# A change to a kernel

A Trainium2 kernel in Tile for eight cores. Each change is traced through the code before it is run; then its result is given, and at the end why.

## The inputs

From the reference program:

~~~python
kernel_name = 'mk_recurrent_d1_jaxref_r8_3ba1ff'
~~~

The reference program's inputs, by name, type and shape, before any split over the cores:

~~~text
L0_attn_hidden_states: bfloat16 [16, 256, 128]
L0_attn_w_dec_attn: bfloat16 [128, 128]
L0_attn_w_out: bfloat16 [128, 256]
L0_attn_b_out: bfloat16 [128]
L0_ffn_wqkv: bfloat16 [2, 128, 1536]
L0_ffn_q_scale: bfloat16 [2, 64]
L0_ffn_k_scale: bfloat16 [2, 64]
L0_ffn_wo: bfloat16 [2, 512, 128]
L0_ffn_ln_g: bfloat16 [2, 128]
L0_ffn_ln_b: bfloat16 [2, 128]
L0_ffn_w1: bfloat16 [2, 128, 682]
L0_ffn_b1: bfloat16 [2, 682]
L0_ffn_w2: bfloat16 [2, 341, 128]
L0_ffn_b2: bfloat16 [2, 128]
~~~

## The kernel

This version passes the check below. Parts that the changes do not touch are left out, as marked.

~~~python
from contextlib import ExitStack
# ... lines 2 to 7 stand in the diff
AF = mybir.ActivationFunctionType
ALU = mybir.AluOpType
AX = mybir.AxisListType
ET = mybir.EngineType
# ... lines 12 to 17 stand in the diff
    return {"L0_attn_hidden_states": (("core_a", "core_b", "hbm"), None, None)}
def _consts():
    c = {}
    c["eye"] = np.eye(128, dtype=np.float32)
    selr = np.zeros((128, 4, 128), np.float32)
    for g in range(4):
        for q in range(128):
            selr[32 * g + 8 * (q // 32), g, q] = 1.0
    c["selr"] = selr.reshape(128, 512)
    t = np.arange(256, dtype=np.float64)
    hi = np.arange(0, 64, 2, dtype=np.float64)
    inv = 1.0 / 10000.0 ** (hi / 64)
    fr = t[:, None] * inv[None]
    base = (hi + 0.4 * 64) / (1.4 * 64)
    sc = base[None] ** ((t - 128) / 32.0)[:, None]
    tb = np.stack([np.cos(fr) * sc, np.sin(fr) * sc, np.cos(fr) / sc, np.sin(fr) / sc], 0)
    tb = tb.transpose(2, 0, 1)
    c["rope"] = np.tile(tb, (4, 1, 1)).reshape(128, 1024).astype(np.float32)
    p = np.arange(128)
    c["blk"] = (p[:, None] // 32 == np.arange(32)[None, :] // 8).astype(np.float32)
    c["avg"] = np.full((128, 128), 1.0 / 128, np.float32)
    c["cen"] = c["eye"] - 1.0 / 128
    d1 = np.where(p[None] < p[:, None], 0.0, NEG)
    d0 = d1.copy()
    d0[0, 0] = 0.0
    c["decm"] = np.concatenate([d0, d1], 1).astype(np.float32)
    mm = np.zeros((128, 256), np.float32)
    for col in range(256):
        w, i = col // 64, col % 64
        for j in range(128):
            if w == 2:
                kt = 128 + j if j < 64 else j
            else:
                kt = 128 * (w // 2) + j
            qt = 64 * w + i
            ok = 0 <= qt - kt <= 64 and not (w == 0 and j >= 64)
            mm[j, col] = 0.0 if ok else NEG
    c["mm"] = mm
    band = np.full((64, 128), NEG, np.float32)
    for i in range(64):
        band[i, i:64] = 0.0
        band[i, 64 : 64 + i + 1] = 0.0
    ms = np.zeros((128, 2, 128), np.float32)
    for u in range(2):
        for par in range(2):
            b = band.copy()
            if u == 0 and par == 0:
                b[:, :64] = NEG
            ms[64 * par : 64 * par + 64, u] = b
    c["masks"] = ms.reshape(128, 256)
    lm = np.zeros((128, 8, 128), np.float32)
    for h in range(8):
        lm[:64, h] = band
        lm[64 + h, h] = -1.0
        lm[72, h, :64] = NEG
    c["lm"] = lm.reshape(128, 1024)
    mg = np.zeros((128, 256), np.float32)
    for w in range(4):
        mg[:64, 64 * w : 64 * w + 64] = np.eye(64)
    mg[72, :64] = 1.0
    c["maug"] = mg
    c["swap"] = np.roll(c["eye"], 64, 0)
    return c
class Ps:
    def __init__(self, kind):
        self.kind, self.users, self.slot, self.left = kind, [], None, 0
class Op:
    def __init__(self, alts, deps, ps, tbl, release):
        self.alts, self.deps, self.ps, self.tbl, self.release = alts, deps, ps, tbl, release
class Graph:
    def __init__(self):
        self.ops = []
    def op(self, eng, cost, fn, deps=(), ps=(), tbl=None, release=0.0, alts=()):
        al = [(eng, cost, fn, [])] + [(a + ([],))[:4] if len(a) == 3 else a for a in alts]
        o = Op(al, [d for d in deps if d is not None], list(ps), tbl, release)
        o.id = len(self.ops)
        for p in o.ps:
            p.users.append(o)
            p.id = p.users[0].id * 4 + o.ps.index(p) if len(p.users) == 1 else p.id
        self.ops.append(o)
        return o
def build(E):
# ... lines 100 to 164 left out
        E.DVE.tensor_copy(out=E.vtq[:], in_=sm(p)[:, 0:8])
        E.DVE.tensor_scalar(out=E.vtqn[:], in0=sm(p)[:, 0:8], scalar1=-1.0, scalar2=None, op0=ALU.mult)
# ... lines 167 to 172 left out
        E.DVE.tensor_copy(out=E.vtl[:], in_=sm(p)[:, 0:6])
        E.DVE.tensor_copy(out=E.lnbb[:], in_=E.vtl[:, 2:4])
    o_vt = op("DVE", 0.2, f, [t], [p])
    tabs, perm, b1c_o = [], [], []
    for l in range(2):
        tl = []
        for qk in range(2):
            tq = []
            for a in range(2):
                col = 4 * qk + 2 * l
                def f(l=l, qk=qk, a=a, col=col):
                    E.DVE.tensor_scalar(
                        out=E.ctab[l][:, qk, a, :], in0=E.rope[:, 2 * qk, :],
                        scalar1=E.vtq[:, col + a : col + a + 1], scalar2=None, op0=ALU.mult,
                    )
                def f2(l=l, qk=qk, a=a, col=col):
                    E.ACT.activation(out=E.ctab[l][:, qk, a, :], in_=E.rope[:, 2 * qk, :], func=AF.Copy,
                                     scale=E.vtq[:, col + a : col + a + 1])
                tq.append(op("DVE", 0.196, f, [o_vtq], release=5.5, alts=[("ACT", 0.31, f2)]))
                def f(l=l, qk=qk, a=a, col=col):
                    E.DVE.tensor_scalar(
                        out=E.stab[l][:, qk, a, :], in0=E.rope[:, 2 * qk + 1, :],
                        scalar1=E.vtq[:, col + 1 - a : col + 2 - a], scalar2=(-1.0 if a == 0 else 1.0),
                        op0=ALU.mult, op1=ALU.mult,
                    )
                def f2(l=l, qk=qk, a=a, col=col):
                    sc = E.vtq if a else E.vtqn
                    E.ACT.activation(out=E.stab[l][:, qk, a, :], in_=E.rope[:, 2 * qk + 1, :], func=AF.Copy,
                                     scale=sc[:, col + 1 - a : col + 2 - a])
# ... lines 202 to 260 left out
        E.POOL.tensor_copy(out=E.wdf[:], in_=E.wdec[:])
        E.POOL.tensor_copy(out=E.woh[:], in_=E.wout[:])
# ... lines 263 to 269 left out
        E.DVE.tensor_copy(out=E.wT[:].rearrange("p a b -> p (a b)"), in_=sm(p, FH)[:, 0:256])
# ... lines 271 to 360 left out
    for s in range(2):
        hs_o = hs0[s]
        for l in range(2):
# ... lines 364 to 522 left out
            for hi in range(2):
# ... lines 524 to 536 left out
                def f(s=s, l=l, hi=hi, p=p):
                    ov = big(p)[:, :, 0:260].rearrange("p u (h d) -> p u h d", h=4)
                    rec = E.recs[:, s, l, hi].rearrange("p (u h) -> p u h", u=2)
                    E.DVE.reciprocal(out=rec, in_=ov[:, :, :, 64])
                    E.DVE.tensor_tensor(
                        out=E.on[s][:, :, hi].rearrange("p u (h d) -> p u h d", h=4), in0=ov[:, :, :, 0:64],
# ... lines 543 to 603 left out
            pg, pa = PB(), PB()
# ... lines 605 to 610 left out
            ta = op("PE", 0.64, lambda s=s, l=l, p=pa: ffn_mm(s, l, 0, p), [o_hn], [pa])
            hgo = []
            for c in range(3):
# ... lines 614 to 618 left out
                def f(s=s, l=l, c=c, p=pa):
# ... lines 620 to 624 left out
                hgo.append(op("DVE", 0.396, f, [t, ta, b1c_o[l]], [pa]))
# ... lines 626 to 647 left out
            else:
# ... lines 649 to 675 left out
                def f(s=s, p=p):
                    E.DVE.scalar_tensor_tensor(out=E.gu[s][:], in0=sm(p)[:, 0:256], scalar=0.5, in1=E.gw[s][:],
                                               op0=ALU.mult, op1=ALU.mult)
                    E.DVE.tensor_tensor(out=E.mine[s][:, 0:256], in0=E.gu[s][:], in1=E.xtok[:, s, :], op=ALU.add)
# ... lines 680 to 688 left out
    def f():
        E.DVE.tensor_tensor(
            out=E.fl[:], in0=E.flga[:], in1=E.thr[:].rearrange("p s k -> p (s k)").unsqueeze(1).broadcast_to([128, 8, 8]),
            op=ALU.is_le,
        )
        E.DVE.tensor_reduce(out=E.fm[:], in_=E.fl[:].rearrange("p r k -> p (r k)"), axis=AX.X, op=ALU.min)
# ... lines 695 to 701 left out
        E.DVE.tensor_copy(out=E.fi[:], in_=sm(p)[0:1, 0:1])
# ... lines 703 to 706 left out
def slow_path(tc, E, consts, outs_view):
    nc = tc.nc
    ACT, DVE, POOL, PE, SP = E.ACT, E.DVE, E.POOL, E.PE, E.SP
    with ExitStack() as es:
# ... lines 711 to 718 left out
        cbs = cst.tile([128, consts["n"]], BF, name="scb")
        SP.dma_start(out=cbs[:], in_=consts["cb"][:, :])
# ... lines 721 to 724 left out
        maug.append(cst.tile([128, 256], BF, name="smaug"))
# ... lines 726 to 739 left out
        def shift(dst, src):
            DVE.tensor_copy(out=dst[0:64, :], in_=src[0:64, :])
            DVE.tensor_copy(out=dst[64:128, 1:256], in_=src[64:128, 0:255])
        def attention(l, s, x):
            shift(hsA[s], x)
            qk = wk.tile([128, 2, 2, 2, 256], FH, name="sqk")
            sq = wk.tile([128, 4, 2, 256], BF, name="ssq")
# ... lines 747 to 781 left out
            rb = [wk.tile([128, 256], BF, name=f"srb{k}") for k in range(2)]
# ... lines 783 to 801 left out
            m = wk.tile([128, 2, 8], BF, name="sm_")
# ... lines 803 to 840 left out
            rec = wk.tile([128, 2, 2, 4], F32, name="srec")
            for u in range(2):
                pb = psbig()
                for hi in range(2):
                    for hh in range(4):
                        for par in range(2):
                            w, h = 2 * u + par, 4 * hi + hh
                            V = val[s] if par else vst[s]
                            PE.matmul(pb[64 * par : 64 * par + 64, hi, 65 * hh : 65 * hh + 65],
                                      lhsT=pT[:, hh, hi, 64 * w : 64 * w + 64], rhs=V[:, u, h, :],
                                      start=True, stop=True, **kw)
                ov = pb[:, :, 0:260].rearrange("p x (h d) -> p x h d", h=4)
                DVE.reciprocal(out=rec[:, u], in_=ov[:, :, :, 64])
                DVE.tensor_tensor(out=on[:, u].rearrange("p (x h d) -> p x h d", x=2, h=4), in0=ov[:, :, :, 0:64],
                                  in1=rec[:, u].unsqueeze(3).broadcast_to([128, 2, 4, 64]), op=ALU.mult)
            po = pssm(FH)
            pov = po[:].rearrange("p (c t) -> p c t", c=4)
            for u in range(2):
                for c in range(4):
                    PE.transpose(pov[:, c, 128 * u : 128 * u + 128], on[:, u, 128 * c : 128 * c + 128], E.eye)
            oT = wk.tile([128, 4, 256], FH, name="soT")
            DVE.tensor_copy(out=oT[:], in_=pov)
            pw = pssm()
            for c in range(4):
                PE.matmul(pw[:, 0:256], lhsT=E.wo[l][:, c, :], rhs=oT[:, c, :], start=(c == 0), stop=(c == 3))
            x1 = wk.tile([128, 256], F32, name="sx1")
            DVE.tensor_tensor(out=x1[:], in0=pw[:, 0:256], in1=x[:], op=ALU.add)
            return x1
        def feedforward(l, s, x1):
            shift(hsA[s], x1)
            pc = pssm()
            PE.matmul(pc[:, 0:256], lhsT=E.H("cen"), rhs=hsA[s][:], start=True, stop=True)
            s2 = wk.tile([128, 256], BF, name="ss2")
            ACT.activation(out=s2[:], in_=pc[:, 0:256], func=AF.Square)
            pvv = pssm()
            PE.matmul(pvv[:, 0:256], lhsT=E.B("avg"), rhs=s2[:], start=True, stop=True)
            rst = wk.tile([128, 256], F32, name="srst")
            ACT.activation(out=rst[:], in_=pvv[:, 0:256], func=AF.Ln, bias=E.epsv[:, 0:1])
            ACT.activation(out=rst[:], in_=rst[:], func=AF.Exp, scale=-0.5)
            hn = wk.tile([128, 256], FH, name="shn")
            DVE.scalar_tensor_tensor(out=hn[:], in0=pc[:, 0:256], scalar=E.vtl[:, l : l + 1], in1=rst[:],
                                     op0=ALU.mult, op1=ALU.mult)
            pbs = []
            for a in (1, 0):
                pbf = psbig()[:].rearrange("p b t -> p (b t)")
                for c in range(3):
                    PE.matmul(pbf[0:114, 256 * c : 256 * c + 256], lhsT=E.w1[l][:, a, 114 * c : 114 * c + 114],
                              rhs=hn[:], start=(c != 1), stop=True, **kw)
                pbs.append(pbf)
            ACT.preload_act_table_set(GELUSET)
            gl = wk.tile([114, 3, 256], FH, name="sgl")
            hg = wk.tile([114, 3, 256], FH, name="shg")
            for c in range(3):
                sl = slice(256 * c, 256 * c + 256)
                ACT.activation(out=gl[:, c], in_=pbs[0][0:114, sl], func=AF.Gelu, bias=E.b1c[:, l, 1, c : c + 1])
                DVE.scalar_tensor_tensor(out=hg[:, c], in0=pbs[1][0:114, sl], scalar=E.b1c[:, l, 0, c : c + 1],
                                         in1=gl[:, c], op0=ALU.add, op1=ALU.mult)
            return hg
        for s in range(2):
            x = E.xT[s]
            for l in range(2):
                ACT.preload_act_table_set(EXPSET)
                x1 = attention(l, s, x)
                hg = feedforward(l, s, x1)
                pw = pssm()
                if l == 0:
                    for c in range(3):
                        PE.matmul(pw[:, 0:256], lhsT=E.w2[l][:, c, :], rhs=hg[:, c, :], start=(c == 0), stop=(c == 2))
                    x = wk.tile([128, 256], F32, name="sx2")
                    DVE.scalar_tensor_tensor(out=x[:], in0=pw[:, 0:256], scalar=E.vtl[:, 4:5], in1=x1[:],
                                             op0=ALU.add, op1=ALU.add)
                    continue
                for u in range(2):
                    o = pw[:, 128 * u : 128 * u + 128]
                    for c in range(3):
                        PE.matmul(o, lhsT=hg[:, c, u:256:2], rhs=E.w2[1][:, c, :], start=(c == 0), stop=False, **kw)
                    PE.matmul(o, lhsT=x1[:, u:256:2], rhs=E.eyef[:], start=False, stop=False, **kw)
                    PE.matmul(o, lhsT=E.onesrow[:, 0:128], rhs=E.brow[:, 1, :], start=False, stop=True, **kw)
                th = wk.tile([128, 256], F32, name="sth")
                ACT.activation(out=th[:], in_=pw[:, 0:256], func=AF.Tanh, scale=0.5)
                DVE.scalar_tensor_tensor(out=th[:], in0=th[:], scalar=1.0, in1=E.sts[s][:], op0=ALU.add, op1=ALU.mult)
                DVE.scalar_tensor_tensor(out=th[:], in0=pw[:, 0:256], scalar=0.5, in1=th[:], op0=ALU.mult, op1=ALU.mult)
                DVE.tensor_tensor(out=E.mine[s][:, 0:256], in0=th[:], in1=E.xtok[:, s, :], op=ALU.add)
        with tc.collective(replica_groups=[list(range(8))], shared_outs=[e[:] for e in E.every], sems=1) as col:
            for s in range(2):
                col.remote_dma_broadcast_einops(E.every[s][:], E.mine[s][:], remote_sem=col.sems[0], repeat="R p f -> S p R f")
            col.wait_inc(col.sems[0], 32, acquire=[e[:] for e in E.every])
        for s in range(2):
            SP.dma_start(out=outs_view[:, s], in_=E.every[s][:])
SLOTS = {"big": 3, "sm": 2}
ORDER = [
    (0, 0), (6, 0), (1, 0), (7, 0), (2, 0), ('warm', 8, 'big', 0), (3, 0), (8, 0), (25, 0), (5, 1), (12, 0), (26,
    1), (45, 0), (4, 1), (13, 0), (14, 0), ('warm', 1, 'big', 0), (89, 0), (23, 0), (32, 1), (20, 0), (9, 0), (18,
    1), (17, 0), (86, 0), (24, 0), (19, 1), (22, 0), (92, 0), (41, 0), (21, 0), (90, 0), (10, 0), (11, 0), (87, 0),
    ('warm', 3, 'big', 2), (219, 0), (91, 2), (213, 0), (110, 1), (109, 0), (93, 0), (220, 0), (88, 2), ('warm', 2,
    'big', 0), (94, 0), (214, 1), (95, 0), (98, 0), (99, 1), (106, 1), (15, 0), (216, 0), (16, 0), (100, 0), (42,
    0), (215, 2), (221, 0), (97, 1), (222, 0), (43, 1), (111, 0), (217, 0), ('warm', 2, 'big', 1), (103, 0), (49,
    0), (46, 0), (29, 0), (113, 0), (37, 1), (104, 0), (233, 1), (218, 2), (47, 0), (101, 0), (112, 0), (48, 1),
    (54, 0), (102, 0), (105, 0), (117, 0), (55, 0), (225, 0), (107, 0), (232, 1), (119, 0), (56, 0), (226, 0), (118,
    0), (108, 0), (227, 0), (71, 0), (96, 1), (57, 0), (114, 0), (59, 0), (72, 0), (38, 0), (124, 0), (237, 0), (58,
    0), (73, 0), (236, 1), (60, 0), (125, 0), (116, 0), (115, 0), (33, 0), (228, 0), (74, 0), (76, 0), (120, 0),
    (229, 0), (234, 0), (75, 0), (238, 1), (230, 0), (121, 0), (77, 0), (240, 0), (231, 0), (235, 0), (36, 0), (223,
    0), (122, 0), (126, 0), (241, 0), (123, 1), (44, 0), (127, 1), (128, 0), (224, 0), (243, 0), (239, 0), (69, 0),
    (129, 0), (242, 0), (70, 0), (78, 0), (52, 0), (131, 1), (244, 0), (130, 1), (53, 0), (61, 0), (245, 0), (79,
    0), (132, 0), (247, 0), (80, 0), (133, 0), (34, 0), (246, 0), (50, 0), (35, 0), (134, 0), (51, 0), (135, 0),
    (248, 0), ('warm', 1, 'big', 2), (27, 0), (251, 0), (28, 0), (136, 0), (249, 0), (252, 0), (137, 0), (250, 0),
    (62, 0), (63, 0), (253, 0), (255, 0), (254, 1), (81, 0), (139, 0), (256, 0), (82, 1), (143, 0), (64, 0), (258,
    1), (138, 0), (65, 1), (257, 1), (141, 0), (140, 0), (259, 0), (66, 0), (144, 0), (260, 0), (142, 0), (261, 0),
    (67, 1), ('warm', 1, 'big', 2), (145, 0), (147, 0), (262, 0), (146, 0), ('warm', 3, 'big', 2), (151, 0), (263,
    0), (148, 0), (152, 1), (264, 0), (39, 0), (68, 0), (149, 0), (153, 2), (30, 0), (270, 0), ('warm', 2, 'sm', 0),
    (265, 0), (40, 0), (150, 2), (172, 1), (268, 0), (154, 0), (31, 1), (271, 0), (160, 0), (266, 0), (269, 0),
    (161, 1), (267, 0), (155, 0), (168, 0), ('warm', 3, 'big', 1), (272, 0), (167, 1), (156, 0), (274, 0), (273, 0),
    (162, 0), (157, 1), ('warm', 2, 'big', 1), (278, 0), (171, 0), (158, 0), (279, 0), (165, 0), (159, 1), (275, 0),
    (169, 1), (173, 0), (281, 0), (166, 0), (280, 2), (276, 0), ('warm', 1, 'big', 2), (163, 0), (174, 0), (175, 0),
    (164, 0), (277, 2), (299, 1), (282, 0), (179, 0), (295, 0), (287, 0), (180, 0), (283, 0), (288, 0), (181, 0),
    (170, 0), (289, 0), (298, 1), ('warm', 2, 'big', 0), (186, 0), (294, 0), (176, 0), (187, 0), (290, 0), (178, 0),
    (296, 0), (291, 0), (302, 0), (177, 0), (300, 1), (297, 0), (284, 0), (182, 0), (292, 0), (183, 0), (303, 0),
    (293, 0), (188, 0), (305, 0), (286, 1), (285, 0), (184, 0), (301, 0), (304, 0), (189, 1), ('warm', 2, 'big', 2),
    (306, 0), (185, 1), (309, 0), (308, 0), (190, 0), (310, 0), (191, 0), (307, 0), (313, 0), (192, 1), (83, 0),
    (193, 1), (314, 0), (311, 0), (84, 1), (312, 0), (212, 0), ('warm', 1, 'big', 0), (315, 0), (339, 0), (340, 0),
    (317, 0), (316, 1), (194, 0), (318, 0), (195, 0), (196, 0), (319, 0), (197, 0), (320, 0), ('warm', 3, 'big', 0),
    (321, 0), (322, 0), (198, 0), ('warm', 2, 'big', 0), (323, 0), (199, 0), (324, 0), (207, 0), (325, 0), (341, 0),
    ('warm', 3, 'big', 2), (326, 0), (342, 0), (200, 0), (201, 0), (203, 0), (202, 0), (205, 0), (204, 0), (332, 0),
    (327, 0), (206, 0), (328, 0), (343, 0), (330, 0), (333, 0), (208, 0), (85, 0), (329, 0), (334, 0), (209, 0),
    (331, 0), (210, 0), ('warm', 1, 'big', 1), (335, 0), (211, 0), (336, 0), (344, 0), (337, 0), (338, 0), (345, 0)
]
PSLOT = {
    12: 0, 36: 0, 52: 1, 60: 1, 108: 1, 156: 1, 168: 0, 184: 1, 200: 1, 208: 1, 216: 1, 224: 1, 248: 0, 256: 1, 264:
    1, 276: 1, 284: 0, 292: 0, 316: 1, 324: 1, 332: 1, 344: 1, 356: 0, 368: 1, 376: 1, 392: 0, 404: 0, 412: 0, 452:
    1, 453: 2, 480: 0, 488: 0, 496: 0, 504: 1, 512: 0, 528: 0, 548: 1, 552: 0, 580: 1, 592: 1, 604: 2, 616: 0, 624:
    0, 640: 1, 652: 1, 660: 1, 700: 2, 701: 1, 728: 2, 736: 1, 744: 0, 752: 0, 760: 0, 776: 1, 796: 0, 800: 1, 828:
    1, 852: 2, 864: 0, 876: 0, 884: 1, 900: 0, 912: 1, 920: 1, 960: 2, 961: 1, 988: 0, 996: 1, 1004: 2, 1012: 1,
    1020: 0, 1036: 0, 1056: 0, 1060: 2, 1088: 1, 1100: 0, 1112: 1, 1124: 0, 1132: 0, 1148: 1, 1160: 1, 1168: 1,
    1208: 0, 1209: 1, 1236: 2, 1244: 0, 1252: 1, 1260: 1, 1268: 0, 1284: 0, 1304: 2, 1308: 0, 1336: 0, 1368: 0
}
def kernel(tc, ins, outs):
    nc = tc.nc
    ACT, DVE, POOL, PE, SP = nc.scalar, nc.vector, nc.gpsimd, nc.tensor, nc.sync
    hid = ins["L0_attn_hidden_states"]
    wdec_d, wout_d, bout_d = ins["L0_attn_w_dec_attn"], ins["L0_attn_w_out"], ins["L0_attn_b_out"]
    wqkv_d, qs_d, ks_d = ins["L0_ffn_wqkv"], ins["L0_ffn_q_scale"], ins["L0_ffn_k_scale"]
    wo_d, lng_d, lnb_d = ins["L0_ffn_wo"], ins["L0_ffn_ln_g"], ins["L0_ffn_ln_b"]
    w1_d, b1_d, w2_d, b2_d = ins["L0_ffn_w1"], ins["L0_ffn_b1"], ins["L0_ffn_w2"], ins["L0_ffn_b2"]
    out = outs[0]
    cc = _consts()
    def pack(order, dt, name):
        off, n = {}, 0
        for k in order:
            off[k] = (n, n + cc[k].shape[1])
            n += cc[k].shape[1]
        return off, n, nc.inline_tensor(np.concatenate([cc[k] for k in order], 1).astype(dt), name=name)
    offh, nh, ch_d = pack(["eye", "cen", "selr"], np.float16, "chc")
    offb, nb, cb_d = pack(["blk", "avg", "decm", "mm"], ml_dtypes.bfloat16, "cbc")
    rope_d = nc.inline_tensor(cc["rope"].astype(np.float16), name="ropec")
    offs, ns, cs_d = pack(["eye", "selr", "masks", "lm", "swap", "maug"], ml_dtypes.bfloat16, "csc")
    slow_c = dict(off=offs, n=ns, cb=cs_d)
    eyef_d = nc.inline_tensor(cc["eye"].astype(np.float32), name="eyefc")
    class Env:
        pass
    E = Env()
    E.relu = set()
    E.ACT, E.DVE, E.POOL, E.PE, E.SP = ACT, DVE, POOL, PE, SP
    ops = build(E)
    for o in ops:
        for p in o.ps:
            p.slot = PSLOT[p.id]
    with ExitStack() as es:
        cst = es.enter_context(tc.tile_pool(name="cst", bufs=1))
        es.enter_context(nc.allow_low_precision("16-bit operands"))
        es.enter_context(nc.allow_non_contiguous_dma("small params"))
        fast = es.enter_context(ExitStack())
        psp = fast.enter_context(tc.psum_pool(name="psp", bufs=1))
        fast.enter_context(tc.manual_schedule(engines={ET.Activation, ET.PE, ET.DVE, ET.Pool}))
        def T(shape, dt, name):
            t = cst.tile(shape, dt, name=name)
            setattr(E, name, t)
            return t
        def T2(shape, dt, name):
            ts = [cst.tile(shape, dt, name=f"{name}{s}") for s in range(2)]
            setattr(E, name, ts)
            return ts
        E.big = [psp.tile([128, 2, 512], F32, name=f"big{i}") for i in range(SLOTS["big"])]
        E.sm = [psp.tile([128, 512], F32, name=f"sm{i}") for i in range(SLOTS["sm"])]
        T([128, 2, 256], BF, "xtok")
        SP.dma_start(out=E.xtok[:], in_=hid.rearrange("s (p u) d -> p s (u d)", u=2))
        ch = cst.tile([128, nh], FH, name="ch")
        ACT.dma_start(out=ch[:], in_=ch_d[:, :])
        ACT.preload_act_table_set(EXPSET)
        T2([128, 1536], BF, "wq")
        SP.dma_start(out=E.wq[0][:], in_=wqkv_d[0])
        cb = cst.tile([128, nb], BF, name="cb")
        ACT.dma_start(out=cb[:], in_=cb_d[:, :])
        T([128, 4, 256], FH, "rope")
        SP.dma_start(out=E.rope[:], in_=rope_d[:, :].rearrange("p (a t) -> p a t", a=4))
        T([8, 32], BF, "qraw")
        T([6, 128], BF, "lrow")
        T([114, 2, 2, 3], BF, "b1raw")
        T([1, 2, 128], BF, "brow")
        T2([128, 4, 128], BF, "wo")
        T2([128, 2, 342], BF, "w1")
        T2([114, 3, 128], BF, "w2")
        T([128, 128], BF, "wdec")
        T([128, 256], BF, "wout")
        T([128, 128], F32, "eyef")
        POOL.dma_start(out=E.qraw[0:4, :], in_=qs_d.rearrange("l (a d) -> (l a) d", a=2))
        POOL.dma_start(out=E.qraw[4:8, :], in_=ks_d.rearrange("l (a d) -> (l a) d", a=2))
        SP.dma_start(out=E.lrow[0:2, :], in_=lng_d[:, :])
        SP.dma_start(out=E.lrow[2:4, :], in_=lnb_d[:, :])
        POOL.dma_start(out=E.lrow[4:6, :], in_=b2_d[:, :])
        T([128, 4], F32, "epsv")
        T([1, 256], BF, "onesrow")
        T2([128, 257], FH, "hsA")
        T2([128, 257], FH, "hsF")
        T2([128, 2, 8, 65], FH, "val")
        T2([128, 8, 65], FH, "vsw")
        T([128, 512], FH, "wz")
        T([128, 2, 4], BF, "flg")
        T([128, 8, 8], BF, "flga")
        T([128, 2, 4], F32, "thr")
        T([128, 8, 8], BF, "fl")
        T([128, 1], BF, "fm")
        T([1, 1], mybir.dt.int32, "fi")
        T2([128, 256], BF, "mine")
        DVE.memset(E.wz[:], 0.0)
        DVE.memset(E.epsv[:, 0:1], 1e-5)
        DVE.memset(E.epsv[:, 1:2], HALF_LN_LNS)
        DVE.memset(E.epsv[:, 2:3], -1e-24)
        DVE.memset(E.epsv[:, 3:4], LNS * 1e-24)
        DVE.memset(E.b1raw[:], 0.0)
        for l in range(2):
            DVE.memset(E.w1[l][:, :, 341:342], 0.0)
            DVE.memset(E.w2[l][96:114, 2, :], 0.0)
        DVE.memset(E.onesrow[:], 1.0)
        DVE.memset(E.thr[:, :, 0:2], 5e4)
        DVE.memset(E.thr[:, :, 2:3], -1e-30)
        DVE.memset(E.thr[:, :, 3:4], 1e25)
        for s in range(2):
            for t in (E.hsA[s], E.hsF[s]):
                DVE.memset(t[64:128, 0:1], 0.0)
                DVE.memset(t[0:64, 256:257], 0.0)
            DVE.memset(E.val[s][:, :, :, 64:65], 1.0)
        POOL.dma_start(out=E.brow[:, 0, :], in_=bout_d.rearrange("(o d) -> o d", o=1))
        POOL.dma_start(out=E.brow[:, 1, :], in_=b2_d[1:2, :])
        for l in range(2):
            if l == 1:
                SP.dma_start(out=E.wq[1][:], in_=wqkv_d[1])
            SP.dma_start(out=E.wo[l][:], in_=wo_d[l].rearrange("(c p) d -> p c d", p=128))
            SP.dma_start(out=E.w1[l][:, :, 0:341], in_=w1_d[l].rearrange("d (a f) -> d a f", a=2))
            SP.dma_start(out=E.w2[l][:, 0:2, :], in_=w2_d[l, 0:228].rearrange("(c p) d -> p c d", p=114))
            SP.dma_start(out=E.w2[l][0:113, 2, :], in_=w2_d[l, 228:341])
            if l == 0:
                b1v = b1_d.rearrange("l (a f) -> (l a) f", a=2)
                b1t = E.b1raw[:].rearrange("p l a c -> p (l a) c")
                for c in range(3):
                    n = min(114, 341 - 114 * c)
                    SP.dma_start(out=b1t[0:n, :, c], in_=b1v[:, 114 * c : 114 * c + n].rearrange("k p -> p k"))
                SP.dma_start(out=E.eyef[:], in_=eyef_d[:, :])
                SP.dma_start(out=E.wdec[:], in_=wdec_d[:, :])
                SP.dma_start(out=E.wout[:], in_=wout_d[:, :])
        def H(k, a=0, b=None):
            lo, hi = offh[k]
            return ch[:, lo + a : (hi if b is None else lo + b)]
        def B(k, a=0, b=None):
            lo, hi = offb[k]
            return cb[:, lo + a : (hi if b is None else lo + b)]
        E.H, E.B, E.eye = H, B, H("eye")
        E.xt4 = E.xtok[:].rearrange("p s (u d) -> p (s u) d", u=2)
        T([128, 4, 6], F32, "stt")
        T([128, 4, 2], F32, "mv")
        T([128, 4], F32, "rs0")
        T([128, 4, 128], FH, "xh")
        T([128, 4, 128], F32, "xn")
        T([8, 128], BF, "qrep")
        T([128, 8], F32, "vtq")
        T([128, 8], F32, "vtqn")
        T([128, 6], F32, "vtl")
        T([128, 2], BF, "lnbb")
        T([114, 2, 2, 3], F32, "b1c")
        T2([128, 2, 2, 256], FH, "ctab")
        T2([128, 2, 2, 256], FH, "stab")
        T2([128, 8, 128], BF, "wqp")
        T([128, 128], F32, "wdf")
        T([128, 256], FH, "woh")
        T([128, 2, 128], FH, "wT")
        T([128, 2, 2, 2, 8], F32, "recs")
        for nm, shape, dt in (
            ("xT", [128, 256], F32), ("xb", [128, 256], FH), ("xnat", [128, 2, 128], FH), ("qf", [128, 256], F32),
            ("nm", [128, 4], F32), ("pr", [128, 384], FH), ("rc", [128, 2], F32), ("prT", [128, 384], FH),
            ("cT", [128, 256], FH), ("so", [128, 256], F32), ("sts", [128, 256], FH),
            ("qk", [128, 2, 2, 2, 256], FH), ("sq", [128, 2, 2, 2, 256], BF), ("r", [128, 256], F32),
            ("rb", [128, 256], FH), ("rbc", [128, 2, 2, 256], FH), ("t1", [128, 2, 2, 2, 256], FH),
            ("t2", [128, 2, 2, 2, 256], FH), ("qkr", [128, 2, 2, 2, 256], FH), ("pT", [128, 4, 2, 256], BF),
            ("on", [128, 2, 2, 256], FH), ("oT", [128, 4, 256], FH), ("s2", [128, 256], BF), ("rst", [128, 256], F32), ("hn", [128, 256], FH), ("gl", [114, 3, 256], FH),
            ("hg", [114, 3, 256], FH), ("th", [128, 256], FH), ("gu", [128, 256], FH), ("gw", [128, 256], FH),
            ("every", [128, 8, 256], BF),
        ):
            T2(shape, dt, nm)
        ov = out.rearrange("(r s) (p u) d -> p s r (u d)", r=8, u=2)
        box = {}
        def sendf():
            col = tc.collective(
                replica_groups=[list(range(8))], shared_outs=[E.every[0][:], E.every[1][:], E.flga[:]], sems=3
            )
            box["cm"], box["col"], box["n"] = col, col.__enter__(), []
            box["col"].remote_dma_broadcast_einops(
                E.flga[:], E.flg[:].rearrange("p s k -> p (s k)"), remote_sem=box["col"].sems[2],
                repeat="R p f -> S p R f",
            )
# ... lines 1149 to 1163 stand in the diff
                PE.matmul(t, lhsT=E.wz[:, 0:128], rhs=E.wz[:], start=True, stop=True, skip_group_check=True)
        E.send, E.sendf = send, sendf
        table = "E"
        for e in ORDER:
            if e[0] == "warm":
                warm(e[1], e[2], e[3])
                continue
            o = ops[e[0]]
            if o.tbl and o.tbl != table:
                ACT.preload_act_table_set(EXPSET if o.tbl == "E" else GELUSET)
                table = o.tbl
            o.alts[e[1]][2]()
        fast.close()
        good = nc.values_load(E.fi[0:1, 0:1], min_val=0, max_val=128)
        with tc.If(good < 128):
            slow_path(tc, E, slow_c, ov)
~~~

## The check

Each version is built for the chip and then run in the instruction-level simulator with its race detector on. The run must end, and the outputs must be finite and agree with the reference within bounds. A version can fail by a data race, a semaphore race, a deadlock, NaN or inf, wrong values, a read of memory that it has not written, or a refusal by the build. The simulator fills memory that was never written with NaN and refuses most reads of bytes that still belong to an earlier tile. Tile gives a tile its slot at its first write; tiles of one tag take their slots in the order in which the code first writes them, while other ready work may be reordered; a deadlock over slots is found when the kernel is built.

## Change 1, to the kernel above

~~~diff
--- before.py
+++ after.py
@@ -2,6 +2,7 @@
 import ml_dtypes
 import numpy as np
 from concourse import mybir
+from concourse.libnrt import PhysicalAddress, get_dma_mask_from_physical, logical_to_physical_core_id
 BF = mybir.dt.bfloat16
 FH = mybir.dt.float16
 F32 = mybir.dt.float32
@@ -12,6 +13,10 @@
 EXPSET = "natural_log_exp_and_others"
 GELUSET = "gelu_and_others"
 NEG = -1e30
+LANES = 8
+def engines(src, dst, n):
+    mask = get_dma_mask_from_physical(src, dst)
+    return sum(1 << e for e in [e for e in range(16) if mask >> e & 1][:n])
 LNS = 2.0 ** 24
 HALF_LN_LNS = 12.0 * float(np.log(2.0))
 def input_shard_spec():
@@ -1149,15 +1154,31 @@
             box["col"].wait_inc(box["col"].sems[2], 16, acquire=[E.flga[:]])
         def send(s):
             col = box["col"]
-            col.remote_dma_broadcast_einops(
-                E.every[s][:], E.mine[s][:], remote_sem=col.sems[s], repeat="R p f -> S p R f"
-            )
             box["n"].append(s)
-            if len(box["n"]) == 2:
+            if len(box["n"]) < 2:
+                return
+            for arm in tc.SwitchCoreId([ET.Pool]):
+                rank = arm.logical % 8
+                lead = PhysicalAddress.from_phys(
+                    logical_to_physical_core_id(arm.logical - rank, arm.node_id_4, trn_type="TRN2"),
+                    node_id=arm.node_id_4,
+                )
+                to = engines(arm.pa.phys, lead.phys, LANES)
+                own = engines(arm.pa.phys, arm.pa.phys, 16)
                 for k in box["n"]:
-                    col.wait_inc(col.sems[k], 16, acquire=[E.every[k][:]])
-                    SP.dma_start(out=ov[:, k], in_=E.every[k][:])
-                box["cm"].__exit__(None, None, None)
+                    col.remote_dma(
+                        E.every[k][:, rank, :], E.mine[k][:], remote_sem=col.sems[k], pid=lead.pnc,
+                        routing_id=lead.rid, dma_engine_mask=to,
+                    )
+                    if rank:
+                        for _ in range(LANES * 8 // 16):
+                            col.remote_sem_update(
+                                col.sems[k], pid=arm.pa.pnc, routing_id=arm.pa.rid, dma_engine_mask=own,
+                            )
+            for k in box["n"]:
+                col.wait_inc(col.sems[k], LANES * 8, acquire=[E.every[k][:]])
+                SP.dma_start(out=ov[:, k], in_=E.every[k][:])
+            box["cm"].__exit__(None, None, None)
         def warm(n, kind, slot):
             for _ in range(n):
                 t = E.sm[slot][:] if kind == "sm" else E.big[slot][:, 0, :]
~~~

### Trace

1. The diff, hunk by hunk.
 - Import: `PhysicalAddress`, `get_dma_mask_from_physical` and `logical_to_physical_core_id`.
 - `LANES = 8` and `engines(src, dst, n)`: keeps the first n set bits of a 16-bit DMA engine mask.
 - `send`, first part: two `remote_dma_broadcast_einops` calls are removed. Each had written `E.every[s]` on all eight cores and raised `col.sems[s]`.
 - `send`, second part: a `SwitchCoreId` on Pool. Each arm issues, per k, one `remote_dma` of `E.mine[k]` into `E.every[k][:, rank, :]` on `lead`. Arms with nonzero rank also send updates to their own `col.sems[k]`.
 - `send`, tail: the wait goes from 16 to `LANES * 8`. The stores to `ov[:, k]` and the `__exit__` move out of the arms.
 No tile, tag, PSUM bank or shape is added.

2. When does the new code run? `send(s)` appends to `box["n"]` and returns while the length is 1. On the second call both halves go out together.
 `E.mine[s][:, 0:256]` is written by `E.DVE.tensor_tensor(out=E.mine[s][:, 0:256], ...)`, and `mine` is `[128, 256]` BF, so the source is fully written. The first half is only sent later than before. The calling lines are left out, but the list is counted the same way as before. This part closes.

3. Shapes. `E.every[k]` is `[128, 8, 256]` BF, so `E.every[k][:, rank, :]` is `[128, 256]` BF, and `E.mine[k][:]` is the same. No cast is involved, and rank runs 0 to 7, within bounds.
 Both operands lie in SBUF, with 128 partitions in dim 0. Slices for different ranks are disjoint, so eight writers into the lead do not overlap. No data race here.

4. Destination, by hand.
 - `arm.logical = 0`: rank = 0, `arm.logical - rank = 0`, so lead is core 0. It writes its own slice 0.
 - `arm.logical = 3`: rank = 3, lead is logical 0. It writes slice 3 of core 0.
 - `arm.logical = 7`: rank = 7, lead is logical 0. It writes slice 7 of core 0.
 So after the data phase core 0 holds slices 0 to 7 of both halves. Cores 1 to 7 are the destination of no `remote_dma` at all.

5. Does the lead's wait fit its increments? In the passing code a broadcast meets 16 per receiver from eight senders, which is 2 per sender, and the slow path's 32 on one semaphore for two broadcasts agrees with that.
 The Trainium skill says that each participating DMA engine posts a +1 after its data. With a mask of 8 engines a sender gives 8, and eight senders give 64, equal to `LANES * 8`. The wait needs every sender's full count, so no subset of slices can satisfy it.
 This rests on each mask from src to lead having at least 8 set bits. The body of `get_dma_mask_from_physical` is not printed, so a shortage, which would hang core 0, cannot be settled.

6. Do the other cores pass their wait? For `rank != 0` the loop runs `LANES * 8 // 16` = 4 times with a mask of up to 16 engines. Four updates of 16 give 64, if one update posts one increment per engine.
 Core 3, for example: after the four updates `sems[0]` = 64, and likewise `sems[1]` = 64. `wait_inc(col.sems[k], 64, ...)` is met.
 Core 0 skips these updates, so its count is not inflated. No other core increments a nonlead's `sems[0]` or `sems[1]`. `sems[2]`, used by `sendf`, is untouched. On these counts there is neither a deadlock nor two competing sets of increments.

7. What do the nonlead waits guard? The question is whether the 64 self-updates stand for any data. The updates carry only a semaphore, issued by the core to itself. `acquire=[E.every[k][:]]` declares the tile ready, but puts no bytes in it.
 The next line outside the arms, run by every core, is `SP.dma_start(out=ov[:, k], in_=E.every[k][:])`. On core 3 this reads all eight slices of `E.every[0]`.
 Who wrote them? `every` is created by `T2` in the `cst` pool. In the printed parts the writers are the removed broadcast, the new `remote_dma` into the lead, and the slow path's broadcast. No memset of `every` is printed. Core 3 does not even copy its own `mine` into its own slice 3.
 So on cores 1 to 7 the store reads bytes that were never filled.

8. Could the slow path fill them? `slow_path` does broadcast `E.every[s]` to all ranks and store again, but only under `tc.If(good < 128)`.
 `good` comes from `E.fi`, which follows the flags of `E.flga`, still broadcast to all cores. With inputs the fast path accepts, the branch is skipped and the earlier stores remain.
 If the branch were taken, its data would overwrite the outputs. The drawn inputs give no sign that it is.

9. Does a nonlead output matter? `ov = out.rearrange("(r s) (p u) d -> p s r (u d)", r=8, u=2)` covers all ranks' rows in each core's `out`, and the passing code gives every core a complete copy. The output's placement is not printed: the visible spec names only the sharded input.
 If all eight copies are inspected, seven are bad. If only rank 0's copy is taken, it is complete by step 4. This is the main way to a pass.

10. What form does the fault take? `every` is BF, and the simulator fills unwritten memory with NaN. The store is a plain DMA with the same dtype on both sides, so on cores 1 to 7 it carries NaN into `out`.
 The tile is declared as acquired and is not shared with an earlier tile: `cst` has `bufs=1` and distinct names. The refusal of bytes belonging to an earlier tile is thus not the obvious trigger. The copy would finish and NaN would be found in the output. A check on never-written reads at the DMA is the nearby alternative.

11. Remaining places. The sends read `E.mine[k]`, which only the slow path rewrites; `__exit__` stands after the waits and stores, before that path. The lead's slices are not written again before the second collective. Whether a sender's own completion is awaited is inside the builder and not visible.
 Space is unchanged, and no transposing DMA is printed near these remote writes, so the hang which the Trainium skill's debugging page describes is not called up by a printed line.

12. Weighing. The counts on semaphores close at 64 on each side, given enough engines in the masks. The certain fact is that seven cores satisfy their waits by their own updates and then store a tile nobody filled. The likeliest first failure is NaN in the outputs of cores 1 to 7. Behind it stand a never-written read caught directly, and a pass if only the lead's copy is compared. The self-updates that stand in for absent data look like a measurement of a gather to one core, not a finished exchange.

Verdict before the run: it produces NaN or inf (chance of passing: 17 in 100).

### Result

The version read memory that it had not written, or went out of bounds.

~~~text
concourse.bass_interp.WorkerFailure: Worker process crashed during simulation: 2 (exit code 1), 3 (exit code 1), 4 (exit code 1), 5 (exit code 1), 6 (exit code 1), 7 (exit code 1), 8 (exit code 1)
Worker 2 raised RuntimeError: Attempt to read data for sbuf tensor every0_278 (id: 125) accessed memory that's uninitialized
(The other workers' errors are in this exception's `raised`, and on stderr.)
~~~

## Why change 1 failed

Another version passed the same check. Against the failing version (the hunks that bear on the fault; one other is left out):

~~~diff
--- before.py
+++ after.py
@@ -999,6 +999,7 @@
     rope_d = nc.inline_tensor(cc["rope"].astype(np.float16), name="ropec")
     offs, ns, cs_d = pack(["eye", "selr", "masks", "lm", "swap", "maug"], ml_dtypes.bfloat16, "csc")
     slow_c = dict(off=offs, n=ns, cb=cs_d)
+    zero_d = nc.inline_tensor(np.zeros((128, 4096), ml_dtypes.bfloat16), name="zeroc")
     eyef_d = nc.inline_tensor(cc["eye"].astype(np.float32), name="eyefc")
     class Env:
         pass
@@ -1137,14 +1138,16 @@
             ("t2", [128, 2, 2, 2, 256], FH), ("qkr", [128, 2, 2, 2, 256], FH), ("pT", [128, 4, 2, 256], BF),
             ("on", [128, 2, 2, 256], FH), ("oT", [128, 4, 256], FH), ("s2", [128, 256], BF), ("rst", [128, 256], F32), ("hn", [128, 256], FH), ("gl", [114, 3, 256], FH),
             ("hg", [114, 3, 256], FH), ("th", [128, 256], FH), ("gu", [128, 256], FH), ("gw", [128, 256], FH),
-            ("every", [128, 8, 256], BF),
         ):
             T2(shape, dt, nm)
+        T([128, 2, 8, 256], BF, "slots")
+        E.every = [E.slots[:, s] for s in range(2)]
+        SP.dma_start(out=E.slots[:], in_=zero_d[:, :].rearrange("p (s r f) -> p s r f", s=2, r=8))
         ov = out.rearrange("(r s) (p u) d -> p s r (u d)", r=8, u=2)
         box = {}
         def sendf():
             col = tc.collective(
-                replica_groups=[list(range(8))], shared_outs=[E.every[0][:], E.every[1][:], E.flga[:]], sems=3
+                replica_groups=[list(range(8))], shared_outs=[E.slots[:], E.flga[:]], sems=3
             )
             box["cm"], box["col"], box["n"] = col, col.__enter__(), []
             box["col"].remote_dma_broadcast_einops(
@@ -1176,8 +1179,8 @@
                                 col.sems[k], pid=arm.pa.pnc, routing_id=arm.pa.rid, dma_engine_mask=own,
                             )
             for k in box["n"]:
-                col.wait_inc(col.sems[k], LANES * 8, acquire=[E.every[k][:]])
-                SP.dma_start(out=ov[:, k], in_=E.every[k][:])
+                col.wait_inc(col.sems[k], LANES * 8, acquire=[E.every[k]])
+                SP.dma_start(out=ov[:, k], in_=E.every[k])
             box["cm"].__exit__(None, None, None)
         def warm(n, kind, slot):
             for _ in range(n):
~~~

In each Pool arm, `lead` comes from `arm.logical - rank`, which is logical core 0 for ranks 0 to 7. Every `col.remote_dma(E.every[k][:, rank, :], ...)` therefore lands on core 0, and cores 1 to 7 receive nothing.

Their counts are made by themselves: `if rank:` runs 64 // 16 = 4 updates of 16, so `LANES * 8` = 64 is met. `wait_inc` orders later reads and puts no bytes in the tile. Then every core runs `SP.dma_start(out=ov[:, k], in_=E.every[k][:])`. On cores 1 to 7 no printed line has filled `every0`. The message fits: workers 2 to 8 crash, worker 1, the lead, does not. Rule, from the message: the simulator refuses a `dma_start`'s read of SBUF bytes that nothing has written, and the store's source is such a read.

The repair makes one tile `slots` and fills it by `SP.dma_start(out=E.slots[:], in_=zero_d...)`. That removes the unwritten read. It does not deliver the absent slices: cores 1 to 7 would store zeros unless the slow path runs (not run on a chip). So it silences the check.

The NaN fill and this refusal belong to the simulator; a chip would likely copy old bytes to seven outputs and leave core 0's copy sound.

The trace in hindsight. The cause was reached, but the forecast named the wrong form of failure. Step 4 (all sends go to core 0) and step 7 (the self-updates bring no bytes, the store reads anyway) decided it.

Step 10 is false: "The copy would finish and NaN would be found in the output". The store's read itself was refused, which the step kept only as a nearby alternative. Step 12 repeats it with "The likeliest first failure is NaN in the outputs of cores 1 to 7".

The counts of 64 stand recounted: 8 × 8 on the lead, 4 × 16 elsewhere. Step 5's doubt about masks probably closes: no printed hunk of the passing version changes them, though one hunk is not shown. Step 9's doubt probably closes too: if the slow path was skipped there, zeros on seven cores passed, so their copies do not decide the check. Its "main way to a pass" was none for this version, since the read is refused before any output is compared. Step 1 is wrong in a detail: the stores and `__exit__` leave `if len(box["n"]) == 2:`, as the old code had no arms. Both rested on unprinted code.

To carry over. When a broadcast to all cores becomes a gather to one, check on each other core who writes the receive tile before its unconditional store reads it. Self-made semaphore counts meet a wait but fill no bytes.
